# Slot count of the shared 4 KiB work tag, and the order of the softplus correction, in the background stage of the Mamba/conv block

A Trainium2 kernel in Tile, reviewed for correctness before it was run.

## The reference

~~~python
import numpy as np
import jax
import jax.numpy as jnp
def _softmax(x, axis=-1):
    return jax.nn.softmax(x, axis=axis)
def _gelu(x):
    return jax.nn.gelu(x, approximate=True)
def _silu(x):
    return jax.nn.silu(x)
def _sigmoid(x):
    return jax.nn.sigmoid(x)
def _layernorm(x, axis=-1, eps=1e-5):
    m = jnp.mean(x, axis=axis, keepdims=True)
    v = jnp.var(x, axis=axis, keepdims=True)
    return (x - m) / jnp.sqrt(v + eps)
def _scatter_add(tgt, idx, src, axis=0):
    return tgt.at[idx].add(src)
def _segment_sum(src, seg, n):
    return jax.ops.segment_sum(src, seg, n)
kernel_name = 'mk_conv_attn_hybrid_d2_conv_nchw384_bd3b13'
def setup_inputs(seed: int = 0):
    np.random.seed(seed)
    _w = jnp.asarray
    def _rec_inputs():
        import jax
        import jax.numpy as jnp
        _gk = jax.random.key(seed)
        x = -0.0005963 + 1.001 * jax.random.normal(jax.random.fold_in(_gk, 1), (8, 384, 32, 32), jnp.float32)
        return x
    x = _rec_inputs()
    def _L0_conv_setup():
        import jax, jax.numpy as jnp
        import numpy as np
        D_STATE = 16
        D_CONV = 4
        def rmsnorm(x, w, eps=1e-06):
            return x * jax.lax.rsqrt(jnp.mean(x * x, axis=-1, keepdims=True) + eps) * w
        def silu(x):
            return x * jax.nn.sigmoid(x)
        def mamba(x, in_proj_w, conv1d_w, conv1d_b, x_proj_w, dt_proj_w, dt_proj_b, A_log, D_param, out_proj_w):
            B, L, C = x.shape
            dt_rank = dt_proj_w.shape[1]
            xz = jnp.einsum('blc,ec->ble', x, in_proj_w)
            u, z = jnp.split(xz, 2, axis=-1)
            uc = jax.lax.conv_general_dilated(u.transpose(0, 2, 1), conv1d_w[:, None, :], (1,), [(D_CONV - 1, 0)], dimension_numbers=('NCH', 'OIH', 'NCH'), feature_group_count=C)
            u = silu((uc + conv1d_b[None, :, None]).transpose(0, 2, 1))
            x_dbl = jnp.einsum('blc,ec->ble', u, x_proj_w)
            dt, Bm, Cm = jnp.split(x_dbl, [dt_rank, dt_rank + D_STATE], axis=-1)
            delta = jax.nn.softplus(jnp.einsum('blr,dr->bld', dt, dt_proj_w) + dt_proj_b)
            A = -jnp.exp(A_log)
            deltaA = jnp.exp(delta[..., None] * A)
            deltaBu = (delta * u)[..., None] * Bm[:, :, None, :]
            def step(h, inp):
                dA, dBu, c = inp
                h = dA * h + dBu
                return (h, jnp.einsum('bdn,bn->bd', h, c))
            h0 = jnp.zeros((B, C, D_STATE), x.dtype)
            _, ys = jax.lax.scan(step, h0, (deltaA.transpose(1, 0, 2, 3), deltaBu.transpose(1, 0, 2, 3), Cm.transpose(1, 0, 2)))
            y = ys.transpose(1, 0, 2) + u * D_param
            y = y * silu(z)
            return jnp.einsum('bld,od->blo', y, out_proj_w)
        key = jax.random.key(seed)
        ks = jax.random.split(key, 10)
        B, C, H, W = (8, 384, 32, 32)
        dt_rank = 24
        s = 0.02
        f32 = jnp.float32
        return {'x': jax.random.normal(ks[0], (B, C, H, W), f32), 'norm_w': jnp.ones((C,), f32), 'in_proj_w': jax.random.normal(ks[1], (2 * C, C), f32) * s, 'conv1d_w': jax.random.normal(ks[2], (C, D_CONV), f32) * 0.2, 'conv1d_b': jnp.zeros((C,), f32), 'x_proj_w': jax.random.normal(ks[3], (dt_rank + 2 * D_STATE, C), f32) * s, 'dt_proj_w': jax.random.normal(ks[4], (C, dt_rank), f32) * 0.1, 'dt_proj_b': jax.random.uniform(ks[5], (C,), f32, -4.0, -2.0), 'A_log': jnp.log(jnp.tile(jnp.arange(1, D_STATE + 1, dtype=f32), (C, 1))), 'D_param': jnp.ones((C,), f32), 'out_proj_w': jax.random.normal(ks[6], (C, C), f32) * s, 'scale_mod': jnp.full((1,), 0.25, f32), 'dw_w': jax.random.normal(ks[7], (C, 3, 3), f32) * 0.1, 'dw_b': jnp.zeros((C,), f32), 'res_scale': jnp.full((1,), 0.5, f32)}
    _L0_conv_all = _L0_conv_setup()
    _L0_conv_in = {k: v for k, v in _L0_conv_all.items() if k in ('norm_w', 'in_proj_w', 'conv1d_w', 'conv1d_b', 'x_proj_w', 'dt_proj_w', 'dt_proj_b', 'A_log', 'D_param', 'out_proj_w', 'scale_mod', 'dw_w', 'dw_b', 'res_scale', )}
    del _L0_conv_all
    def _L1_attn_setup():
        import jax, jax.numpy as jnp
        import numpy as np
        B, T, C = (4, 2048, 384)
        NUM_HEADS, HEAD_SIZE = (6, 64)
        key = jax.random.key(seed)
        ks = jax.random.split(key, 6)
        s = 1.0 / np.sqrt(C)
        return {'x': jax.random.normal(ks[0], (B, T, C), dtype=jnp.float32), 'Wq': jax.random.normal(ks[1], (C, NUM_HEADS * HEAD_SIZE), dtype=jnp.float32) * s, 'bq': jnp.zeros((NUM_HEADS * HEAD_SIZE,), dtype=jnp.float32), 'Wk': jax.random.normal(ks[2], (C, NUM_HEADS * HEAD_SIZE), dtype=jnp.float32) * s, 'bk': jnp.zeros((NUM_HEADS * HEAD_SIZE,), dtype=jnp.float32), 'Wv': jax.random.normal(ks[3], (C, NUM_HEADS * HEAD_SIZE), dtype=jnp.float32) * s, 'bv': jnp.zeros((NUM_HEADS * HEAD_SIZE,), dtype=jnp.float32), 'Wo': jax.random.normal(ks[4], (NUM_HEADS * HEAD_SIZE, C), dtype=jnp.float32) * s, 'bo': jnp.zeros((C,), dtype=jnp.float32)}
    _L1_attn_all = _L1_attn_setup()
    _L1_attn_in = {k: v for k, v in _L1_attn_all.items() if k in ('Wq', 'bq', 'Wk', 'bk', 'Wv', 'bv', 'Wo', 'bo', )}
    del _L1_attn_all
    def _L1_ffn_setup():
        import jax, jax.numpy as jnp
        import numpy as np
        D_MODEL = 384
        D_FF = 1536
        key = jax.random.key(seed)
        k_x, k1, k2, k3, k4 = jax.random.split(key, 5)
        std = 0.02
        return {'x': jax.random.normal(k_x, (16, 2048, D_MODEL), dtype=jnp.float32), 'c_fc_1': std * jax.random.normal(k1, (1536, 32), dtype=jnp.float32), 'c_fc_2': std * jax.random.normal(k2, (1, 12), dtype=jnp.float32), 'c_proj_1': std * jax.random.normal(k3, (32, 1536), dtype=jnp.float32), 'c_proj_2': std * jax.random.normal(k4, (12, 1), dtype=jnp.float32)}
    _L1_ffn_all = _L1_ffn_setup()
    _L1_ffn_in = {k: v for k, v in _L1_ffn_all.items() if k in ('c_fc_1', 'c_fc_2', 'c_proj_1', 'c_proj_2', )}
    del _L1_ffn_all
    return {
        "x": x,
        "L0_conv_norm_w": _L0_conv_in["norm_w"],
        "L0_conv_in_proj_w": _L0_conv_in["in_proj_w"],
        "L0_conv_conv1d_w": _L0_conv_in["conv1d_w"],
        "L0_conv_conv1d_b": _L0_conv_in["conv1d_b"],
        "L0_conv_x_proj_w": _L0_conv_in["x_proj_w"],
        "L0_conv_dt_proj_w": _L0_conv_in["dt_proj_w"],
        "L0_conv_dt_proj_b": _L0_conv_in["dt_proj_b"],
        "L0_conv_A_log": _L0_conv_in["A_log"],
        "L0_conv_D_param": _L0_conv_in["D_param"],
        "L0_conv_out_proj_w": _L0_conv_in["out_proj_w"],
        "L0_conv_scale_mod": _L0_conv_in["scale_mod"],
        "L0_conv_dw_w": _L0_conv_in["dw_w"],
        "L0_conv_dw_b": _L0_conv_in["dw_b"],
        "L0_conv_res_scale": _L0_conv_in["res_scale"],
        "L1_attn_Wq": _L1_attn_in["Wq"],
        "L1_attn_bq": _L1_attn_in["bq"],
        "L1_attn_Wk": _L1_attn_in["Wk"],
        "L1_attn_bk": _L1_attn_in["bk"],
        "L1_attn_Wv": _L1_attn_in["Wv"],
        "L1_attn_bv": _L1_attn_in["bv"],
        "L1_attn_Wo": _L1_attn_in["Wo"],
        "L1_attn_bo": _L1_attn_in["bo"],
        "L1_ffn_c_fc_1": _L1_ffn_in["c_fc_1"],
        "L1_ffn_c_fc_2": _L1_ffn_in["c_fc_2"],
        "L1_ffn_c_proj_1": _L1_ffn_in["c_proj_1"],
        "L1_ffn_c_proj_2": _L1_ffn_in["c_proj_2"],
    }
def reference(x, L0_conv_norm_w, L0_conv_in_proj_w, L0_conv_conv1d_w, L0_conv_conv1d_b, L0_conv_x_proj_w, L0_conv_dt_proj_w, L0_conv_dt_proj_b, L0_conv_A_log, L0_conv_D_param, L0_conv_out_proj_w, L0_conv_scale_mod, L0_conv_dw_w, L0_conv_dw_b, L0_conv_res_scale, L1_attn_Wq, L1_attn_bq, L1_attn_Wk, L1_attn_bk, L1_attn_Wv, L1_attn_bv, L1_attn_Wo, L1_attn_bo, L1_ffn_c_fc_1, L1_ffn_c_fc_2, L1_ffn_c_proj_1, L1_ffn_c_proj_2):
    import jax
    import jax.numpy as jnp
    def _L0_conv_ref(x, norm_w, in_proj_w, conv1d_w, conv1d_b, x_proj_w, dt_proj_w, dt_proj_b, A_log, D_param, out_proj_w, scale_mod, dw_w, dw_b, res_scale):
        import jax, jax.numpy as jnp
        import numpy as np
        D_STATE = 16
        D_CONV = 4
        def rmsnorm(x, w, eps=1e-06):
            return x * jax.lax.rsqrt(jnp.mean(x * x, axis=-1, keepdims=True) + eps) * w
        def silu(x):
            return x * jax.nn.sigmoid(x)
        def mamba(x, in_proj_w, conv1d_w, conv1d_b, x_proj_w, dt_proj_w, dt_proj_b, A_log, D_param, out_proj_w):
            B, L, C = x.shape
            dt_rank = dt_proj_w.shape[1]
            xz = jnp.einsum('blc,ec->ble', x, in_proj_w)
            u, z = jnp.split(xz, 2, axis=-1)
            uc = jax.lax.conv_general_dilated(u.transpose(0, 2, 1), conv1d_w[:, None, :], (1,), [(D_CONV - 1, 0)], dimension_numbers=('NCH', 'OIH', 'NCH'), feature_group_count=C)
            u = silu((uc + conv1d_b[None, :, None]).transpose(0, 2, 1))
            x_dbl = jnp.einsum('blc,ec->ble', u, x_proj_w)
            dt, Bm, Cm = jnp.split(x_dbl, [dt_rank, dt_rank + D_STATE], axis=-1)
            delta = jax.nn.softplus(jnp.einsum('blr,dr->bld', dt, dt_proj_w) + dt_proj_b)
            A = -jnp.exp(A_log)
            deltaA = jnp.exp(delta[..., None] * A)
            deltaBu = (delta * u)[..., None] * Bm[:, :, None, :]
            def step(h, inp):
                dA, dBu, c = inp
                h = dA * h + dBu
                return (h, jnp.einsum('bdn,bn->bd', h, c))
            h0 = jnp.zeros((B, C, D_STATE), x.dtype)
            _, ys = jax.lax.scan(step, h0, (deltaA.transpose(1, 0, 2, 3), deltaBu.transpose(1, 0, 2, 3), Cm.transpose(1, 0, 2)))
            y = ys.transpose(1, 0, 2) + u * D_param
            y = y * silu(z)
            return jnp.einsum('bld,od->blo', y, out_proj_w)
        B, C, H, W = x.shape
        x_cl = x.transpose(0, 2, 3, 1)
        xn_cl = rmsnorm(x_cl, norm_w)
        x_norm = xn_cl.transpose(0, 3, 1, 2)
        x_flat = xn_cl.reshape(B, H * W, C)
        mparams = (in_proj_w, conv1d_w, conv1d_b, x_proj_w, dt_proj_w, dt_proj_b, A_log, D_param, out_proj_w)
        fwd = mamba(x_flat, *mparams)
        bwd = jnp.flip(mamba(jnp.flip(x_flat, axis=1), *mparams), axis=1)
        g = (fwd + bwd) * scale_mod
        global_feat = g.reshape(B, H, W, C).transpose(0, 3, 1, 2)
        conv = jax.lax.conv_general_dilated(x_norm, dw_w[:, None, :, :], (1, 1), [(1, 1), (1, 1)], dimension_numbers=('NCHW', 'OIHW', 'NCHW'), feature_group_count=C)
        local_feat = jax.nn.sigmoid(conv + dw_b[None, :, None, None]) * x_norm
        return x + res_scale * (global_feat + local_feat)
    def _L1_attn_ref(x, Wq, bq, Wk, bk, Wv, bv, Wo, bo):
        import jax, jax.numpy as jnp
        import numpy as np
        B, T, C = (4, 2048, 384)
        NUM_HEADS, HEAD_SIZE = (6, 64)
        b, t, c = x.shape
        h, d = (NUM_HEADS, HEAD_SIZE)
        q = (x @ Wq + bq).reshape(b, t, h, d)
        k = (x @ Wk + bk).reshape(b, t, h, d)
        v = (x @ Wv + bv).reshape(b, t, h, d)
        scores = jnp.einsum('bthd,bshd->bhts', q, k) / jnp.sqrt(jnp.float32(d))
        causal = jnp.tril(jnp.ones((t, t), dtype=bool))
        scores = jnp.where(causal, scores, -jnp.inf)
        weights = jax.nn.softmax(scores, axis=-1)
        ctx = jnp.einsum('bhts,bshd->bthd', weights, v).reshape(b, t, h * d)
        return ctx @ Wo + bo
    def _L1_ffn_ref(x, c_fc_1, c_fc_2, c_proj_1, c_proj_2):
        import jax, jax.numpy as jnp
        import numpy as np
        D_MODEL = 384
        D_FF = 1536
        w_fc = jnp.kron(c_fc_1, c_fc_2)
        w_proj = jnp.kron(c_proj_1, c_proj_2)
        h = x @ w_fc.T
        h = jax.nn.gelu(h, approximate=False)
        out = h @ w_proj.T
        return out
    def _gn(v, G=32, eps=1e-5):
        B_, C_, H_, W_ = v.shape
        g = v.reshape(B_, G, C_ // G, H_, W_)
        m = jnp.mean(g, axis=(2, 3, 4), keepdims=True)
        s = jnp.var(g, axis=(2, 3, 4), keepdims=True)
        return ((g - m) / jnp.sqrt(s + eps)).reshape(v.shape)
    def _ln_c(v, eps=1e-6):
        m = jnp.mean(v, axis=1, keepdims=True)
        s = jnp.var(v, axis=1, keepdims=True)
        return (v - m) / jnp.sqrt(s + eps)
    def _ln_t(v, eps=1e-5):
        m = jnp.mean(v, axis=-1, keepdims=True)
        s = jnp.var(v, axis=-1, keepdims=True)
        return (v - m) / jnp.sqrt(s + eps)
    def _to_tokens(v):
        B_, C_, H_, W_ = v.shape
        return v.reshape(B_, C_, H_ * W_).transpose(0, 2, 1)
    def _from_tokens(t, like):
        B_, C_, H_, W_ = like.shape
        return t.transpose(0, 2, 1).reshape(B_, C_, H_, W_)
    x = _L0_conv_ref(x, L0_conv_norm_w, L0_conv_in_proj_w, L0_conv_conv1d_w, L0_conv_conv1d_b, L0_conv_x_proj_w, L0_conv_dt_proj_w, L0_conv_dt_proj_b, L0_conv_A_log, L0_conv_D_param, L0_conv_out_proj_w, L0_conv_scale_mod, L0_conv_dw_w, L0_conv_dw_b, L0_conv_res_scale)
    t = _to_tokens(x)
    t = t + _L1_attn_ref(_ln_t(t), L1_attn_Wq, L1_attn_bq, L1_attn_Wk, L1_attn_bk, L1_attn_Wv, L1_attn_bv, L1_attn_Wo, L1_attn_bo)
    t = t + _L1_ffn_ref(_ln_t(t), L1_ffn_c_fc_1, L1_ffn_c_fc_2, L1_ffn_c_proj_1, L1_ffn_c_proj_2)
    x = _from_tokens(t, x)
    return x
_drawn_inputs = setup_inputs
def setup_inputs(seed=0):
    import zlib
    import numpy as np
    out = dict(_drawn_inputs(seed))
    spreads = {'L0_conv_norm_w': (1.0, 0.2),
     'L0_conv_conv1d_b': (0.0, 0.1),
     'L0_conv_D_param': (1.0, 0.2),
     'L0_conv_dw_b': (0.0, 0.1),
     'L1_attn_bq': (0.0, 0.1),
     'L1_attn_bk': (0.0, 0.1),
     'L1_attn_bv': (0.0, 0.1),
     'L1_attn_bo': (0.0, 0.1)}
    factors = {}
    for name, (base, spread) in spreads.items():
        noise = np.random.default_rng([zlib.crc32(name.encode()), seed]).standard_normal(out[name].shape)
        drawn = base * np.exp(spread * noise) if base else spread * noise
        out[name] = jnp.asarray(drawn.astype(out[name].dtype))
    for name, factor in factors.items():
        out[name] = (out[name] * factor).astype(out[name].dtype)
    return out
~~~

## The kernel before

This version deadlocked:

~~~text
DeadlockException: Deadlock detected!
Tile cor_0_0_0_683 (needed by I-684, InstTensorScalarPtr from kernel.py::364) is waiting for a slot of tag 't4' of pool 'bg' (bufs=10); all of that tag's slots are held by de_0_0_0_670, e_0_0_0_669, ln_0_0_0_681, u_0_0_0_400, u_0_0_1_401, u_0_0_2_402, u_0_1_0_403, u_0_1_1_404, u_0_1_2_405, xd_0_0_648.
Tile pd_0_0_2_1_744 (needed by I-745, InstMatmult from kernel.py::84) is waiting for a slot of tag 'm' of pool 'psm' (bufs=3); all of that tag's slots are held by pd_0_0_1_0_705, pd_0_0_1_1_710, pd_0_0_2_0_739.
If the tiles on a line above must be live at the same time, raise bufs= for their tag or give some of them another tag.
  line 792, in kernel: with tile.TileContext(nc) as tc:
~~~

~~~python
from contextlib import ExitStack
import concourse.bass as bass
import concourse.tile as tile
from concourse import mybir
from concourse._compat import with_exitstack
from concourse.masks import make_causal_mask, make_identity
F32 = mybir.dt.float32
BF16 = mybir.dt.bfloat16
AF = mybir.ActivationFunctionType
ALU = mybir.AluOpType
AX = mybir.AxisListType
PSUM = bass.MemoryType.PSUM
DRAM = bass.MemoryType.DRAM
P = 128
B, C, H, W = 8, 384, 32, 32
L = H * W
CT = C // P
HALF = 512
NH = L // HALF
RH = HALF // W
NS = 16
RANK = 24
GC = P // NS
GJ = 4
TAPS = 4
WP = W + 2
PADDED = (H + 2) * WP
XD = RANK + 2 * NS
HEADS, HD = 6, 64
FF = 1536
FT = FF // P
KI, KO = 32, 12
RG = P // KI
COLS = {}
_n = 0
for _name, _w in (
    ("norm_w", 1), ("conv1d_b", 1), ("dt_b", 1), ("D", 1), ("dw_b", 1),
    ("bq", 1), ("bk", 1), ("bo", 1), ("fc2", 1),
    ("conv1d_w", 4), ("dw_w", 9), ("A_log", NS),
):
    COLS[_name] = (_n, _w)
    _n += _w
NCOL = _n
@with_exitstack
def conv_attn_hybrid_kernel(
    ctx: ExitStack,
    tc: tile.TileContext,
    x: bass.AP,
    chan: bass.AP,
    in_wT: bass.AP,
    xp_wT: bass.AP,
    dt_wT: bass.AP,
    out_wT: bass.AP,
    scale_mod: bass.AP,
    res_scale: bass.AP,
    Wq: bass.AP,
    Wk: bass.AP,
    Wv: bass.AP,
    bv: bass.AP,
    Wo: bass.AP,
    fc1T: bass.AP,
    proj1T: bass.AP,
    proj2: bass.AP,
    out: bass.AP,
):
    nc = tc.nc
    const = ctx.enter_context(tc.tile_pool(name="const", bufs=1))
    dram = ctx.enter_context(tc.tile_pool(name="dram", bufs=1, space=DRAM))
    ident = const.tile([P, P], F32, name="ident")
    make_identity(nc, ident)
    ones = const.tile([P, P], F32, name="ones")
    nc.gpsimd.memset(ones, 1.0)
    eps6 = const.tile([P, 1], F32, name="eps6")
    nc.gpsimd.memset(eps6, 1e-6)
    eps5 = const.tile([P, 1], F32, name="eps5")
    nc.gpsimd.memset(eps5, 1e-5)
    cv = const.tile([P, CT, NCOL], F32, name="cv")
    nc.sync.dma_start(cv, chan.rearrange("(c p) k -> p c k", p=P))
    def col(name, c, k=0):
        i = COLS[name][0] + k
        return cv[:, c, i : i + 1]
    x1d = [dram.tile([C, L], F32, name=f"x1d_{b}", tag=f"x1d_{b}") for b in range(B)]
    def mm(out_, lhsT, rhs, first, last):
        nc.tensor.matmul(out_, lhsT=lhsT, rhs=rhs, start=first, stop=last)
    def rsqrt_mean(dst, ssum, eps):
        nc.scalar.activation(dst, ssum, AF.Ln, bias=eps, scale=1.0 / C)
        nc.scalar.activation(dst, dst, AF.Exp, scale=-0.5)
    with ExitStack() as s0:
        w0 = s0.enter_context(tc.tile_pool(name="w0", bufs=1))
        bg = s0.enter_context(tc.tile_pool(name="bg", bufs=2))
        scan = s0.enter_context(tc.tile_pool(name="scan", bufs=1))
        dsc = s0.enter_context(tc.tile_pool(name="dsc", bufs=1, space=DRAM))
        psm = s0.enter_context(tc.tile_pool(name="psm", bufs=3, space=PSUM))
        psb = s0.enter_context(tc.tile_pool(name="psb", bufs=3, space=PSUM))
        psy = s0.enter_context(tc.tile_pool(name="psy", bufs=1, space=PSUM))
        w_in = w0.tile([P, CT, 2 * C], F32, name="w_in")
        nc.sync.dma_start(w_in, in_wT.rearrange("(c p) e -> p c e", p=P))
        w_xp = w0.tile([P, CT, P], F32, name="w_xp")
        nc.gpsimd.memset(w_xp, 0.0)
        xp_w = xp_wT.rearrange("(c p) e -> p c e", p=P)
        for c in range(CT):
            nc.sync.dma_start(w_xp[:, :, c * KI : c * KI + RANK], xp_w[:, :, 0:RANK])
        nc.sync.dma_start(w_xp[:, :, CT * KI : P], xp_w[:, :, RANK:XD])
        w_dt = w0.tile([P, P], F32, name="w_dt")
        for c in range(CT):
            nc.sync.dma_start(w_dt[c * KI : c * KI + RANK, :], dt_wT[:, c * P : (c + 1) * P])
        w_out = w0.tile([P, CT, C], F32, name="w_out")
        nc.sync.dma_start(w_out, out_wT.rearrange("(c p) e -> p c e", p=P))
        res = w0.tile([P, 1], F32, name="res")
        nc.sync.dma_start(res, res_scale.partition_broadcast(P))
        rsm = w0.tile([P, 1], F32, name="rsm")
        nc.sync.dma_start(rsm, scale_mod.partition_broadcast(P))
        nc.vector.tensor_mul(rsm, rsm, res)
        hres = w0.tile([P, 1], F32, name="hres")
        nc.vector.tensor_scalar_mul(hres, res, 0.5)
        hdw = w0.tile([P, CT, 1], F32, name="hdw")
        i0 = COLS["dw_b"][0]
        nc.vector.tensor_scalar_mul(hdw, cv[:, :, i0 : i0 + 1], 0.5)
        a0 = COLS["A_log"][0]
        nA = w0.tile([P, C // GC], F32, name="nA")
        for e in range(GC):
            for j in range(GJ):
                nc.sync.dma_start(
                    nA[e * NS : (e + 1) * NS, :].rearrange("n (a j) -> n a j", j=GJ)[:, :, j],
                    chan.rearrange("(a e j) k -> e j k a", e=GC, j=GJ)[e, j, a0 : a0 + NS, :],
                )
        nc.scalar.activation(nA, nA, AF.Exp)
        nc.vector.tensor_scalar_mul(nA, nA, -1.0)
        dup8 = w0.tile([P, GC, 1], F32, name="dup8")
        dup = w0.tile([P, P], BF16, name="dup")
        nc.vector.tensor_reduce(dup8[:, :, 0], ident.rearrange("p (a e) -> p e a", e=GC), AX.X, ALU.max)
        nc.vector.tensor_copy(dup.rearrange("p (e n) -> p e n", n=NS), dup8.to_broadcast([P, GC, NS]))
        sel = w0.tile([P, GJ, GC, GJ], F32, name="sel")
        nc.gpsimd.memset(sel, 0.0)
        one = w0.tile([P, GC], F32, name="one")
        nc.gpsimd.memset(one, 1.0)
        for base, sign in ((0, 1), (NS - 1, -1)):
            nc.gpsimd.affine_select(
                one, one, pattern=[[-sign * NS, GC]], compare_op=ALU.is_ge, fill=0.0, base=base,
                channel_multiplier=sign,
            )
        for j in range(GJ):
            nc.vector.tensor_copy(sel[:, j, :, j], one)
        eye32 = w0.tile([P, KI], F32, name="eye32")
        nc.vector.tensor_reduce(eye32, ident.rearrange("p (a m) -> p m a", m=KI), AX.X, ALU.max)
        NG = C // KI
        wc = []
        for d in range(2):
            tap = w0.tile([P, NG], F32, name=f"tap_{d}")
            for k in range(TAPS):
                i = COLS["conv1d_w"][0] + (TAPS - 1 - k if d else k)
                nc.sync.dma_start(tap[k * KI : (k + 1) * KI, :], chan.rearrange("(g p) k -> k p g", p=KI)[i])
            w = w0.tile([P, NG, KI], F32, name=f"wc_{d}")
            nc.vector.tensor_mul(
                w, eye32.unsqueeze(1).to_broadcast([P, NG, KI]), tap.unsqueeze(2).to_broadcast([P, NG, KI])
            )
            wc.append(w)
        R3 = 3 * KI
        tap2 = w0.tile([P, 3, NG], F32, name="tap2")
        for dx in range(3):
            for dy in range(3):
                i = COLS["dw_w"][0] + dy * 3 + dx
                nc.sync.dma_start(
                    tap2[dx * KI : (dx + 1) * KI, dy, :], chan.rearrange("(g p) k -> k p g", p=KI)[i]
                )
        wd = w0.tile([P, 3, NG, KI], F32, name="wd")
        for dy in range(3):
            nc.vector.tensor_mul(
                wd[0:R3, dy], eye32[0:R3].unsqueeze(1).to_broadcast([R3, NG, KI]),
                tap2[0:R3, dy, :].unsqueeze(2).to_broadcast([R3, NG, KI]),
            )
        def d32(name, n=B):
            return [dsc.tile([C, L], F32, name=f"{name}_{b}", tag=f"{name}_{b}") for b in range(n)]
        usd = d32("usd")
        zd = d32("zd")
        based = d32("based")
        ygd = d32("ygd")
        urd = [dsc.tile([C, L + 6], F32, name=f"urd_{b}", tag=f"urd_{b}") for b in range(2)]
        xpd = [dsc.tile([C, PADDED], F32, name=f"xpd_{b}", tag=f"xpd_{b}") for b in range(2)]
        ded = [[dsc.tile([C, L], F32, name=f"ded_{b}_{d}", tag=f"ded_{b}_{d}") for d in range(2)] for b in range(B)]
        dusd = [
            [dsc.tile([3, C, L], BF16, name=f"dusd_{b}_{d}", tag=f"dusd_{b}_{d}") for d in range(2)]
            for b in range(B)
        ]
        bcd = [[dsc.tile([2 * NS, L], F32, name=f"bcd_{b}_{d}", tag=f"bcd_{b}_{d}") for d in range(2)] for b in range(B)]
        zero = w0.tile([P, CT, 3], F32, name="zero")
        nc.gpsimd.memset(zero, 0.0)
        for i in range(2):
            for o in (0, L + 3):
                nc.sync.dma_start(
                    urd[i].rearrange("(c p) t -> p c t", p=P)[:, :, o : o + 3], zero
                )
        def t4(name):
            return bg.tile([P, L], F32, tag="t4", name=name, bufs=10)
        def ps(name):
            return psm.tile([P, HALF], F32, tag="m", name=name)
        def grid(t):
            return t.rearrange("p (r w) -> p r w", w=W)
        def half(hf):
            return slice(hf * HALF, (hf + 1) * HALF)
        def chans(c):
            return slice(c * P, (c + 1) * P)
        def inside(t, c, hf):
            return t[:, c].rearrange("p (h w) -> p h w", w=WP)[:, 1 + hf * RH : 1 + (hf + 1) * RH, 1 : 1 + W]
        class Later:
            def __init__(self):
                self.at, self.queue = 0, []
            def put(self, *args):
                self.queue.append((self.at + 2, args))
            def step(self):
                self.at += 1
                while self.queue and self.queue[0][0] <= self.at:
                    nc.sync.dma_start(*self.queue.pop(0)[1])
            def flush(self):
                while self.queue:
                    nc.sync.dma_start(*self.queue.pop(0)[1])
        later = Later()
        def inputs(b):
            xp = bg.tile([P, CT, PADDED], F32, tag="x14", name=f"xp_{b}", bufs=1)
            xg = xp.rearrange("p c (h w) -> p c h w", w=WP)
            xt, sq = [], []
            for c in range(CT):
                t = t4(f"xt_{b}_{c}")
                nc.sync.dma_start(t, x[b, chans(c)].rearrange("p h w -> p (h w)"))
                xt.append(t)
            nc.gpsimd.memset(xg[:, :, 0 : H + 2 : H + 1, :], 0.0)
            nc.gpsimd.memset(xg[:, :, 1 : H + 1, 0 : W + 2 : W + 1], 0.0)
            yield 3
            for c in range(CT):
                t = t4(f"sq_{b}_{c}")
                nc.scalar.activation(t, xt[c], AF.Square)
                sq.append(t)
                yield 1
            pss = []
            for hf in range(NH):
                t = ps(f"pss_{b}_{hf}")
                for c in range(CT):
                    mm(t, ones, sq[c][:, half(hf)], c == 0, c == CT - 1)
                pss.append(t)
                yield 2.6
            for t in pss:
                rsqrt_mean(t, t, eps6)
            yield 2
            for hf in range(NH):
                for c in range(CT):
                    nc.vector.scalar_tensor_tensor(
                        inside(xp, c, hf), grid(xt[c][:, half(hf)]), col("norm_w", c), grid(pss[hf]),
                        ALU.mult, ALU.mult,
                    )
                yield 2
            for c in range(CT):
                later.put(xpd[b % 2][chans(c)], xp[:, c])
            for m in range(CT):
                ut = t4(f"ut_{b}_{m}")
                for hf in range(NH):
                    pu = ps(f"pu_{b}_{m}_{hf}")
                    for c in range(CT):
                        mm(grid(pu), w_in[:, c, chans(m)], inside(xp, c, hf), c == 0, c == CT - 1)
                    nc.scalar.copy(ut[:, half(hf)], pu)
                    yield 2.6
                later.put(urd[b % 2][chans(m), 3 : 3 + L], ut)
            zs = []
            for m in range(CT):
                z = t4(f"z_{b}_{m}")
                for hf in range(NH):
                    pz = ps(f"pz_{b}_{m}_{hf}")
                    for c in range(CT):
                        mm(grid(pz), w_in[:, c, C + m * P : C + (m + 1) * P], inside(xp, c, hf), c == 0, c == CT - 1)
                    nc.scalar.copy(z[:, half(hf)], pz)
                    yield 2.6
                zs.append(z)
            later.flush()
            us = [[t4(f"u_{b}_{d}_{c}") for c in range(CT)] for d in range(2)]
            HT = HALF + 3
            for c in range(CT):
                for hf in range(NH):
                    ct = bg.tile([P, GJ, HT], F32, tag="t8", name=f"ct_{b}_{c}_{hf}")
                    src = urd[b % 2][chans(c)].rearrange("(g p) t -> p g t", p=KI)
                    for k in range(TAPS):
                        o = hf * HALF + k
                        nc.sync.dma_start(ct[k * KI : (k + 1) * KI], src[:, :, o : o + HT])
                    if c == 0 and hf == 0:
                        for z in zs:
                            nc.scalar.activation(z, z, AF.Silu)
                        for m in range(CT):
                            later.put(zd[b][chans(m)], zs[m])
                        yield 5
                    for d in range(2):
                        pc = ps(f"pc_{b}_{c}_{hf}_{d}")
                        for g in range(RG):
                            mm(
                                pc[g * KI : (g + 1) * KI, :], wc[d][:, c * RG + g, :],
                                ct[:, g, 3 * d : 3 * d + HALF], True, True,
                            )
                        nc.scalar.activation(us[d][c][:, half(hf)], pc, AF.Identity, bias=col("conv1d_b", c))
                        yield 1
            for d in range(2):
                for c in range(CT):
                    nc.scalar.activation(us[d][c], us[d][c], AF.Silu)
            yield 7
            yield from local(b, xp)
            for d in range(2):
                yield from steps_of(b, d, us)
        def local(b, xp):
            HW = (RH + 2) * WP
            for c in range(CT):
                xr = t4(f"xr_{b}_{c}")
                nc.sync.dma_start(xr, x[b, chans(c)].rearrange("p h w -> p (h w)"))
                for hf in range(NH):
                    dt_ = bg.tile([P, GJ, HW], F32, tag="t10", name=f"dt_{b}_{c}_{hf}")
                    src = xpd[b % 2][chans(c)].rearrange("(g p) t -> p g t", p=KI)
                    for dx in range(3):
                        o = hf * RH * WP + dx
                        nc.sync.dma_start(dt_[dx * KI : (dx + 1) * KI, :, 0 : HW - 2], src[:, :, o : o + HW - 2])
                    yield 0.5
                    pw = ps(f"pw_{b}_{c}_{hf}")
                    for dy in range(3):
                        for g in range(RG):
                            rhs = dt_[0:R3, g, dy * WP : (dy + RH) * WP].rearrange("p (r w) -> p r w", w=WP)
                            mm(
                                grid(pw[g * KI : (g + 1) * KI, :]), wd[0:R3, dy, c * RG + g, :], rhs[:, :, 0:W],
                                dy == 0, dy == 2,
                            )
                    nc.scalar.activation(pw, pw, AF.Tanh, scale=0.5, bias=hdw[:, c, :])
                    yield 2.6
                    nc.vector.scalar_tensor_tensor(
                        grid(pw), grid(pw), 1.0, inside(xp, c, hf), ALU.add, ALU.mult
                    )
                    nc.vector.scalar_tensor_tensor(
                        xr[:, half(hf)], pw, hres, xr[:, half(hf)], ALU.mult, ALU.add
                    )
                    yield 1.3
                later.put(based[b][chans(c)], xr)
        def steps_of(b, d, us):
            xd = t4(f"xd_{b}_{d}")
            for hf in range(NH):
                px = ps(f"px_{b}_{d}_{hf}")
                for c in range(CT):
                    mm(px, w_xp[:, c, :], us[d][c][:, half(hf)], c == 0, c == CT - 1)
                nc.scalar.copy(xd[:, half(hf)], px)
                yield 2.6
            later.put(bcd[b][d], xd[CT * KI : P, :])
            if d == 0:
                for c in range(CT):
                    t = t4(f"us_{b}_{c}")
                    nc.gpsimd.tensor_add(t, us[0][c], us[1][c])
                    later.put(usd[b][chans(c)], t)
                    yield 2.3
            for c in range(CT):
                n = f"{b}_{d}_{c}"
                e, de = t4(f"e_{n}"), t4(f"de_{n}")
                r = slice(c * KI, c * KI + RANK)
                for hf in range(NH):
                    pd = ps(f"pd_{n}_{hf}")
                    mm(pd, w_dt[r, :], xd[r, half(hf)], True, True)
                    nc.scalar.activation(e[:, half(hf)], pd, AF.Abs, bias=col("dt_b", c))
                    nc.scalar.activation(de[:, half(hf)], pd, AF.Relu, bias=col("dt_b", c))
                    yield 1.4
                nc.scalar.activation(e, e, AF.Exp, scale=-1.0)
                ln = t4(f"ln_{n}")
                nc.scalar.activation(ln, e, AF.Ln, bias=ones[:, 0:1])
                yield 2
                cor = t4(f"cor_{n}")
                nc.vector.tensor_scalar(cor, e, 1.0, 1.0, ALU.add, ALU.subtract)
                yield 1
                nc.gpsimd.tensor_sub(cor, e, cor)
                yield 2.3
                nc.gpsimd.tensor_add(de, de, cor)
                yield 2.3
                nc.gpsimd.tensor_add(de, de, ln)
                to = ded[b][d].rearrange("(c a r) t -> r c a t", a=KI, r=RG)
                for r in range(RG):
                    later.put(to[r, c], de[r * KI : (r + 1) * KI])
                yield 2.3
                du = us[d][c]
                nc.gpsimd.tensor_mul(du, de, du)
                yield 2.3
                for k in range(3):
                    part = bg.tile([P, L], BF16, tag="t2", name=f"part_{n}_{k}")
                    nc.scalar.copy(part, du)
                    later.put(dusd[b][d][k, chans(c)], part)
                    yield 1
                    if k < 2:
                        nc.gpsimd.tensor_sub(du, du, part)
                        yield 2.3
        def finish_image(b):
            yg = []
            for c in range(CT):
                t = t4(f"yg_{b}_{c}")
                nc.sync.dma_start(t, ygd[b][chans(c)])
                yg.append(t)
            yield 3
            for m in range(CT):
                xo = t4(f"xo_{b}_{m}")
                nc.sync.dma_start(xo, based[b][chans(m)])
                yield 0.5
                for hf in range(NH):
                    pg = ps(f"pg_{b}_{m}_{hf}")
                    for c in range(CT):
                        mm(pg, w_out[:, c, chans(m)], yg[c][:, half(hf)], c == 0, c == CT - 1)
                    nc.vector.scalar_tensor_tensor(
                        xo[:, half(hf)], pg, rsm, xo[:, half(hf)], ALU.mult, ALU.add
                    )
                    yield 2.6
                later.put(x1d[b][chans(m)], xo)
        class Beside:
            def __init__(self, *gens):
                self.gens, self.done, self.total = list(gens), 0.0, None
            def one(self):
                while self.gens:
                    w = next(self.gens[0], None)
                    if w is not None:
                        self.done += w
                        return True
                    self.gens.pop(0)
                return False
            def upto(self, amount):
                while self.done < amount and self.one():
                    pass
            def finish(self):
                while self.one():
                    later.step()
        NSTEP = CT * 2 * GJ * RG
        tiles = {}
        def parts(k):
            b, s = divmod(k, NSTEP)
            return b, s // (2 * GJ * RG), s // (GJ * RG) % 2, s // RG % GJ, s % RG
        def load(k):
            b, c, d, j, r = parts(k)
            if r == 0:
                du3 = tiles["du3", k // RG] = scan.tile([P, L], BF16, tag="du3", name=f"du3_{k}", bufs=4)
                src = dusd[b][d][:, chans(c)].rearrange("k (r e j) t -> k r j e t", r=RG, e=GC)
                for q in range(RG):
                    nc.sync.dma_start(du3[q * KI : q * KI + 3 * GC], src[:, q, j])
            dA = tiles["dA", k] = scan.tile([P, L], F32, tag="dA", name=f"dA_{k}", bufs=6)
            src = ded[b][d][chans(c)].rearrange("(e g) t -> g e t", e=GC)[j * RG + r]
            nc.sync.dma_start(dA, src.unsqueeze(1).to_broadcast([GC, NS, L]))
        def load_bc(b, d):
            t = tiles["bc", b, d] = scan.tile([P, 2, L], F32, tag=f"bc{d}", name=f"bc_{b}_{d}")
            for k in range(2):
                nc.sync.dma_start(
                    t[:, k, :], bcd[b][d][k * NS : (k + 1) * NS, :].unsqueeze(0).to_broadcast([GC, NS, L])
                )
        def decay(k):
            b, c, d, j, r = parts(k)
            g = c * (P // GC) + r * GJ + j
            nc.scalar.activation(tiles["dA", k], tiles["dA", k], AF.Exp, scale=nA[:, g : g + 1])
        def spread(k):
            b, c, d, j, r = parts(k)
            rr = slice(r * KI, r * KI + 3 * GC)
            for hf in (1, 0) if d else (0, 1):
                t = tiles["b", k, hf] = psb.tile([P, HALF], F32, tag="b", name=f"b_{k}_{hf}")
                mm(t, dup[rr, :], tiles["du3", k // RG][rr, half(hf)], True, True)
        def recur(k):
            b, c, d, j, r = parts(k)
            h = tiles["h", k] = scan.tile([P, L], F32, tag="h", name=f"h_{k}", bufs=6)
            dA, bc = tiles.pop(("dA", k)), tiles["bc", b, d]
            rev = slice(None, None, -1) if d else slice(None)
            order = (1, 0) if d else (0, 1)
            bs = {hf: tiles.pop(("b", k, hf)) for hf in order}
            for hf in order:
                nc.vector.tensor_mul(bs[hf], bs[hf], bc[:, 0, half(hf)])
            for hf in order:
                at = HALF if d else HALF - 1
                first = 0.0 if hf == order[0] else h[:, at : at + 1]
                nc.vector.tensor_tensor_scan(
                    h[:, half(hf)][:, rev], dA[:, half(hf)][:, rev], bs[hf][:, rev], first, ALU.mult, ALU.add
                )
            nc.gpsimd.tensor_mul(h, h, bc[:, 1, :])
        def sums(k):
            b, c, d, j, r = parts(k)
            if d == 0 and j == 0:
                tiles["y"] = psy.tile([P, NH, HALF], F32, tag="y", name=f"y_{b}_{c}")
            y = tiles["y"]
            hs = [tiles.pop(("h", k - RG + 1 + q)) for q in range(RG)]
            for hf in range(NH):
                for q in range(RG):
                    mm(
                        y[q * KI : (q + 1) * KI, hf, :], sel[:, j].rearrange("p e i -> p (e i)"),
                        hs[q][:, half(hf)], d == 0 and j == 0, d == 1 and j == GJ - 1,
                    )
        def load_gate(k):
            b, c, d, j, r = parts(k)
            tiles["us"] = scan.tile([P, L], F32, tag="us", name=f"yt_{b}_{c}")
            nc.sync.dma_start(tiles["us"], usd[b][chans(c)])
            tiles["zt"] = scan.tile([P, L], F32, tag="zt", name=f"zt_{b}_{c}")
            nc.sync.dma_start(tiles["zt"], zd[b][chans(c)])
        def gate(k):
            b, c, d, j, r = parts(k)
            t, y = tiles["us"], tiles["y"]
            nc.vector.scalar_tensor_tensor(
                t, t, col("D", c), y.rearrange("p a t -> p (a t)"), ALU.mult, ALU.add
            )
            nc.gpsimd.tensor_mul(t, t, tiles["zt"])
            later.put(ygd[b][chans(c)], t)
        NK = B * NSTEP
        PER_C = 2 * GJ * RG
        with tc.manual_schedule():
            beside = Beside(inputs(0))
            beside.finish()
            later.flush()
            for d in range(2):
                load_bc(0, d)
            for k in range(6):
                load(k)
            for k in range(2):
                decay(k)
            spread(0)
            for k in range(NK + 6):
                b, s = divmod(k, NSTEP)
                if k < NK:
                    if s == 0:
                        gens = ([inputs(b + 1)] if b + 1 < B else []) + ([finish_image(b - 1)] if b else [])
                        beside = Beside(*gens)
                        amount = (330 if b + 1 < B else 0) + (20 if b else 0)
                    if b + 1 < B and s == NSTEP - 8:
                        load_bc(b + 1, 0)
                    if b and s == 6:
                        load_bc(b, 1)
                if 6 <= k + 5 < NK:
                    load(k + 5)
                if k + 2 < NK:
                    decay(k + 2)
                if k + 1 < NK:
                    spread(k + 1)
                if k < NK:
                    recur(k)
                if 2 <= k < NK + 2 and (k - 2) % RG == RG - 1:
                    sums(k - 2)
                if 4 <= k < NK + 4 and (k - 4) % PER_C == PER_C - 1:
                    gate(k - 4)
                if k < NK and s % PER_C == PER_C - 12:
                    load_gate(k)
                later.step()
                if k < NK:
                    beside.upto(amount * (s + 1 - 2) / (NSTEP - 16))
                    if s == NSTEP - 9:
                        beside.finish()
                        later.flush()
            later.flush()
            beside = Beside(finish_image(B - 1))
            beside.finish()
            later.flush()
    w1 = ctx.enter_context(tc.tile_pool(name="w1", bufs=1))
    tok = ctx.enter_context(tc.tile_pool(name="tok", bufs=2))
    att = ctx.enter_context(tc.tile_pool(name="att", bufs=2))
    sm = ctx.enter_context(tc.tile_pool(name="sm", bufs=6))
    psp_ = ctx.enter_context(tc.tile_pool(name="psp", bufs=3, space=PSUM))
    psc_ = ctx.enter_context(tc.tile_pool(name="psc", bufs=2, space=PSUM))
    wts = {}
    for name, src in (("q", Wq), ("k", Wk), ("v", Wv), ("o", Wo)):
        wts[name] = w1.tile([P, CT, C], F32, name=f"w_{name}")
        nc.sync.dma_start(wts[name], src.rearrange("(c p) e -> p c e", p=P))
    bvb = w1.tile([P, C], F32, name="bvb")
    nc.sync.dma_start(bvb, bv.partition_broadcast(P))
    w_fc1 = w1.tile([P, FT // RG, P], F32, name="w_fc1")
    for r in range(RG):
        nc.sync.dma_start(
            w_fc1[r * KI : (r + 1) * KI], fc1T.rearrange("i (a r e) -> r i a e", r=RG, e=P)[r]
        )
    w_p1 = w1.tile([P, FT, KI], F32, name="w_p1")
    nc.sync.dma_start(w_p1, proj1T.rearrange("(f p) i -> p f i", p=P))
    neg = w1.tile([P, P], F32, name="neg")
    make_causal_mask(nc, neg, mask_val=-1e30)
    kr1 = w1.tile([P, CT, RG, KI], F32, name="kr1")
    for c in range(CT):
        nc.vector.tensor_scalar_mul(kr1[:, c], ones.rearrange("p (r i) -> p r i", i=KI), col("fc2", c))
        for base, sign in ((c * P, 1), (KO - 1 - c * P, -1)):
            nc.gpsimd.affine_select(
                kr1[:, c], kr1[:, c], pattern=[[0, RG], [-sign * KO, KI]], compare_op=ALU.is_ge, fill=0.0,
                base=base, channel_multiplier=sign,
            )
    kr2 = w1.tile([P, C], F32, name="kr2")
    nc.sync.dma_start(kr2, proj2.partition_broadcast(P))
    for r in range(RG):
        k2 = kr2[r * KI : (r + 1) * KI]
        for base, sign in ((0, 1), (KO - 1, -1)):
            nc.gpsimd.affine_select(
                k2, k2, pattern=[[sign, C]], compare_op=ALU.is_ge, fill=0.0, base=base,
                channel_multiplier=-sign * KO,
            )
    def pair(name):
        return psp_.tile([P, 2, HALF], F32, tag="s", name=name)
    def wide(name):
        return pair(name).rearrange("p a t -> p (a t)")
    def halves():
        return [slice(hf * HALF, (hf + 1) * HALF) for hf in range(NH)]
    def layernorm(dst, src, n):
        pm = wide(f"pm_{n}")
        for hs in halves():
            for c in range(CT):
                mm(pm[:, hs], ones, src[:, c, hs], c == 0, c == CT - 1)
        for c in range(CT):
            nc.vector.scalar_tensor_tensor(dst[:, c, :], pm, -1.0 / C, src[:, c, :], ALU.mult, ALU.add)
        pv = wide(f"pv_{n}")
        sqs = []
        for c in range(CT):
            sq = att.tile([P, L], F32, tag="w4k", name=f"lsq_{n}_{c}", bufs=5)
            nc.scalar.activation(sq, dst[:, c, :], AF.Square)
            sqs.append(sq)
        for hs in halves():
            for c in range(CT):
                mm(pv[:, hs], ones, sqs[c][:, hs], c == 0, c == CT - 1)
        rs = att.tile([P, L], F32, tag="w4k", name=f"lrs_{n}", bufs=5)
        rsqrt_mean(rs, pv, eps5)
        for c in range(CT):
            nc.gpsimd.tensor_mul(dst[:, c, :], dst[:, c, :], rs)
    def start(b):
        x1 = tok.tile([P, CT, L], F32, tag="x1", name=f"x1_{b}")
        nc.sync.dma_start(x1, x1d[b].rearrange("(c p) t -> p c t", p=P))
        xn = tok.tile([P, CT, L], F32, tag="xn", name=f"xn_{b}")
        layernorm(xn, x1, f"a{b}")
        qT = tok.tile([P, CT, L], F32, tag="qT", name=f"qT_{b}", bufs=1)
        kT = tok.tile([P, CT, L], F32, tag="kT", name=f"kT_{b}", bufs=1)
        v = tok.tile([P, L // P, C], F32, tag="v", name=f"v_{b}", bufs=1)
        for m in range(CT):
            for w, dst in (("q", qT), ("k", kT)):
                pq = wide(f"p{w}_{b}_{m}")
                for hs in halves():
                    for c in range(CT):
                        mm(pq[:, hs], wts[w][:, c, m * P : (m + 1) * P], xn[:, c, hs], c == 0, c == CT - 1)
                if w == "q":
                    nc.vector.tensor_scalar(
                        dst[:, m, :], pq, col("bq", m), HD**-0.5, ALU.add, ALU.mult
                    )
                else:
                    nc.scalar.activation(dst[:, m, :], pq, AF.Identity, bias=col("bk", m))
        for t in range(L // P):
            pv = psc_.tile([P, HALF], F32, tag="c", name=f"pvv_{b}_{t}")
            for c in range(CT):
                mm(pv[:, 0:C], xn[:, c, t * P : (t + 1) * P], wts["v"][:, c, :], c == 0, c == CT - 1)
            nc.vector.tensor_add(v[:, t, :], pv[:, 0:C], bvb)
        return x1, qT, kT, v
    def attend(b, hp, hf, qT, kT, v, cT):
        pc = psc_.tile([P, HALF], F32, tag="c", name=f"pc_{b}_{hp}_{hf}")
        nq = HALF // P
        n = f"{b}_{hp}_{hf}"
        top, bottom = slice(0, HD), slice(HD, P)
        pT = att.tile([P, 2, (hf + 1) * nq, nq, P], F32, tag=f"pT{hf}", name=f"pT_{n}", bufs=1)
        for qi in range(nq):
            i = hf * nq + qi
            nk = (i + 1) * P
            segs = [(k0, min(nk, k0 + HALF)) for k0 in range(0, nk, HALF)]
            ss = []
            nmax = sm.tile([P, 2, 2], F32, tag="nmax", name=f"nmax_{n}_{qi}")
            for g, (k0, k1) in enumerate(segs):
                s = pair(f"s_{n}_{qi}_{g}")
                ss.append(s)
                diag = k1 == nk
                for hh, r in enumerate((top, bottom)):
                    mm(s[:, hh, 0 : k1 - k0], qT[r, hp, i * P : nk], kT[r, hp, k0:k1], True, not diag)
                if diag:
                    for hh in range(2):
                        mm(s[:, hh, i * P - k0 : k1 - k0], ident, neg, False, True)
                nc.vector.tensor_reduce(nmax[:, g, :], s[:, :, 0 : k1 - k0], AX.X, ALU.max, negate=True)
            if len(segs) > 1:
                nc.vector.tensor_tensor(nmax[:, 0, :], nmax[:, 0, :], nmax[:, 1, :], ALU.min)
            den = sm.tile([P, 2, 2], F32, tag="den", name=f"den_{n}_{qi}")
            p = att.tile([P, 2, L], F32, tag="w8k", name=f"p_{n}_{qi}", bufs=2)
            for hh in range(2):
                for g, (k0, k1) in enumerate(segs):
                    nc.scalar.activation(
                        p[:, hh, k0:k1], ss[g][:, hh, 0 : k1 - k0], AF.Exp, bias=nmax[:, 0, hh : hh + 1],
                        accum_out=den[:, g, hh : hh + 1],
                    )
            if len(segs) > 1:
                nc.vector.tensor_add(den[:, 0, :], den[:, 0, :], den[:, 1, :])
            nc.vector.reciprocal(den[:, 0, :], den[:, 0, :])
            for hh in range(2):
                nc.gpsimd.tensor_scalar(
                    p[:, hh, 0:nk], p[:, hh, 0:nk], den[:, 0, hh : hh + 1], 1.0, ALU.mult, ALU.mult
                )
                for j0 in range(0, i + 1, 4):
                    j1 = min(i + 1, j0 + 4)
                    t = psc_.tile([P, 4, P], F32, tag="c", name=f"t_{n}_{hh}_{qi}_{j0}")
                    for j in range(j0, j1):
                        nc.tensor.transpose(t[:, j - j0, :], p[:, hh, j * P : (j + 1) * P], ident)
                    if j0 == 0:
                        nc.vector.tensor_copy(pT[:, hh, j0:j1, qi, :], t[:, 0 : j1 - j0, :])
                    else:
                        nc.scalar.copy(pT[:, hh, j0:j1, qi, :], t[:, 0 : j1 - j0, :])
        nj = (hf + 1) * nq
        for j in range(nj):
            q0 = max(0, j - hf * nq)
            for hh, r in enumerate((top, bottom)):
                head = 2 * hp + hh
                mm(
                    pc[r, q0 * P : HALF],
                    v[:, j, head * HD : (head + 1) * HD],
                    pT[:, hh, j, q0:nq, :].rearrange("p q t -> p (q t)"),
                    j == 0,
                    j == nj - 1,
                )
        nc.scalar.copy(cT[:, hp, hf * HALF : (hf + 1) * HALF], pc)
    def project(b, x1, cT):
        for m in range(CT):
            po = wide(f"po_{b}_{m}")
            for hs in halves():
                for c in range(CT):
                    mm(po[:, hs], wts["o"][:, c, m * P : (m + 1) * P], cT[:, c, hs], c == 0, c == CT - 1)
            nc.vector.scalar_tensor_tensor(x1[:, m, :], po, col("bo", m), x1[:, m, :], ALU.add, ALU.add)
    def feed_forward(b, x1):
        xn = tok.tile([P, CT, L], F32, tag="xn", name=f"xn2_{b}")
        layernorm(xn, x1, f"f{b}")
        y = att.tile([P, L], F32, tag="y", name=f"y_{b}", bufs=1)
        py = wide(f"pyf_{b}")
        for hs in halves():
            for c in range(CT):
                mm(py[:, hs], kr1[:, c].rearrange("p r i -> p (r i)"), xn[:, c, hs], c == 0, c == CT - 1)
        nc.vector.tensor_copy(y, py)
        z = att.tile([P, L], F32, tag="y2", name=f"zf_{b}", bufs=1)
        for hf, hs in enumerate(halves()):
            pz = psc_.tile([P, HALF], F32, tag="c", name=f"pzf_{b}_{hf}")
            for a in range(FT // RG):
                for r0 in range(0, RG, 2):
                    ph = pair(f"ph_{b}_{hf}_{a}_{r0}")
                    for r in (r0, r0 + 1):
                        rows_ = slice(r * KI, (r + 1) * KI)
                        mm(ph[:, r - r0, :], w_fc1[rows_, a, :], y[rows_, hs], True, True)
                    g = att.tile([P, 2, HALF], F32, tag="w4k", name=f"g_{b}_{hf}_{a}_{r0}", bufs=5)
                    nc.scalar.activation(g, ph, AF.Gelu)
                    for r in (r0, r0 + 1):
                        mm(
                            pz[r * KI : (r + 1) * KI, :], w_p1[:, a * RG + r, :], g[:, r - r0, :], a == 0,
                            a == FT // RG - 1,
                        )
            nc.vector.tensor_copy(z[:, hs], pz)
        ob = out[b].rearrange("(c p) h w -> c p (h w)", p=P)
        for m in range(CT):
            pe = wide(f"pe_{b}_{m}")
            for hs in halves():
                mm(pe[:, hs], kr2[:, m * P : (m + 1) * P], z[:, hs], True, True)
            nc.vector.tensor_add(x1[:, m, :], pe, x1[:, m, :])
            nc.sync.dma_start(ob[m], x1[:, m, :])
    for b in range(B):
        x1, qT, kT, v = start(b)
        cT = tok.tile([P, CT, L], F32, tag="xn", name=f"cT_{b}")
        for hp in range(HEADS // 2):
            for hf in range(NH):
                attend(b, hp, hf, qT, kT, v, cT)
        project(b, x1, cT)
        feed_forward(b, x1)
def _layout(i):
    import numpy as np
    g = {k: np.asarray(a) for k, a in i.items()}
    l0, at, ff = "L0_conv_", "L1_attn_", "L1_ffn_"
    cols = {
        "norm_w": g[l0 + "norm_w"],
        "conv1d_b": g[l0 + "conv1d_b"],
        "dt_b": g[l0 + "dt_proj_b"],
        "D": g[l0 + "D_param"],
        "dw_b": g[l0 + "dw_b"],
        "bq": g[at + "bq"],
        "bk": g[at + "bk"],
        "bo": g[at + "bo"],
        "fc2": np.tile(g[ff + "c_fc_2"].reshape(-1), KI),
        "conv1d_w": g[l0 + "conv1d_w"],
        "dw_w": g[l0 + "dw_w"].reshape(C, 9),
        "A_log": g[l0 + "A_log"],
    }
    chan = np.concatenate([cols[k].reshape(C, w) for k, (_, w) in COLS.items()], axis=1)
    return {
        "x": g["x"],
        "chan": chan,
        "in_wT": g[l0 + "in_proj_w"].T,
        "xp_wT": g[l0 + "x_proj_w"].T,
        "dt_wT": g[l0 + "dt_proj_w"].T,
        "out_wT": g[l0 + "out_proj_w"].T,
        "scale_mod": g[l0 + "scale_mod"],
        "res_scale": g[l0 + "res_scale"],
        "Wq": g[at + "Wq"],
        "Wk": g[at + "Wk"],
        "Wv": g[at + "Wv"],
        "bv": g[at + "bv"],
        "Wo": g[at + "Wo"],
        "fc1T": g[ff + "c_fc_1"].T,
        "proj1T": g[ff + "c_proj_1"].T,
        "proj2": np.tile(g[ff + "c_proj_2"].reshape(-1), KI),
    }
_OUT = ((B, C, H, W), "float32")
def kernel(**inputs):
    import numpy as np
    import concourse.bacc as bacc
    from concourse.bass_utils import run_bass_kernel_spmd
    nc = bacc.Bacc("TRN2", target_bir_lowering=False, num_devices=1)
    arrays, args = {}, []
    for name, a in _layout(inputs).items():
        a = np.ascontiguousarray(a)
        arrays[f"in_{name}"] = a
        args.append(nc.dram_tensor(f"in_{name}", a.shape, mybir.dt.from_np(a.dtype), kind="ExternalInput").ap())
    args.append(nc.dram_tensor("out_0", _OUT[0], mybir.dt.from_np(np.dtype(_OUT[1])), kind="ExternalOutput").ap())
    with tile.TileContext(nc) as tc:
        conv_attn_hybrid_kernel(tc, *args)
    r = run_bass_kernel_spmd(nc, [arrays], core_ids=[0])
    return r.results[0]["out_0"]
~~~

## The change

The first layer runs the selective scan of one image while a generator prepares the next image and finishes the previous one. All 4 KiB work tiles of that generator share tag `t4`. The change gives the tag 12 slots instead of 10 and adds `ln` into `de` before `cor` is written, so `ln` is dead by the time the correction tile needs a slot. The softplus value `relu(x) + ln(1+e) + (e - ((1+e)-1))` is kept, only summed in another order.

~~~diff
--- before.py
+++ after.py
@@ -190,9 +190,9 @@
                 nc.sync.dma_start(
                     urd[i].rearrange("(c p) t -> p c t", p=P)[:, :, o : o + 3], zero
                 )
         def t4(name):
-            return bg.tile([P, L], F32, tag="t4", name=name, bufs=10)
+            return bg.tile([P, L], F32, tag="t4", name=name, bufs=12)
         def ps(name):
             return psm.tile([P, HALF], F32, tag="m", name=name)
         def grid(t):
             return t.rearrange("p (r w) -> p r w", w=W)
@@ -359,16 +359,15 @@
                 nc.scalar.activation(e, e, AF.Exp, scale=-1.0)
                 ln = t4(f"ln_{n}")
                 nc.scalar.activation(ln, e, AF.Ln, bias=ones[:, 0:1])
                 yield 2
+                nc.gpsimd.tensor_add(de, de, ln)
                 cor = t4(f"cor_{n}")
                 nc.vector.tensor_scalar(cor, e, 1.0, 1.0, ALU.add, ALU.subtract)
-                yield 1
+                yield 2.3
                 nc.gpsimd.tensor_sub(cor, e, cor)
                 yield 2.3
                 nc.gpsimd.tensor_add(de, de, cor)
-                yield 2.3
-                nc.gpsimd.tensor_add(de, de, ln)
                 to = ded[b][d].rearrange("(c a r) t -> r c a t", a=KI, r=RG)
                 for r in range(RG):
                     later.put(to[r, c], de[r * KI : (r + 1) * KI])
                 yield 2.3
~~~

## The check

The check is the build for the chip, then a run in the instruction-level simulator with its race detector on. The run must end, and the outputs must be finite and agree with the reference within bounds. The ways it can end:

A. it passes
B. a data race: two accesses to the same memory (SBUF, PSUM or DRAM) that nothing orders, a PSUM bank conflict among them
C. a semaphore race: a wait that different increments can meet, or an increment or clear that is not ordered with a wait and can change what the wait sees
D. deadlock or hang: instructions wait on each other for ever, whether the build finds the cycle, the simulator stops, or the run times out
E. NaN or inf turns up in an output or on the way
F. wrong values: finite, but they differ from the reference by more than the check allows
G. a read of memory that was never written or still holds another tile's data, or an access out of bounds
H. the build refuses the kernel: no space, an operand or instruction that the hardware rules do not allow, or a check of the builder such as low-precision accumulation
I. the chip stops the program with an error

## The review, before the run

**Slots of `t4` (the earlier deadlock).** At `cor` the live tiles in program order are six `u`, `xd`, `e`, `de` and `cor`, ten in all. `ln` is already read by the moved `nc.gpsimd.tensor_add(de, de, ln)`.

Stores deferred by `Later` add to this.
- During image 0, `finish()` steps after every segment, so no `us_` tile is still waiting for its store at `ln`.
- In the main loop one step is worth 330/80 = 4.125 or 350/80 = 4.375 units, and a store is issued two steps after its put.
- At `e`/`de`, `us_0` was put 6.9 units earlier, so all three `us_` may be pending: 9 + 3 = 12.
- At `ln`, `us_0` is 9.7 units old and gone: 10 + 2 = 12.
- At `cor`: 10 + 1 = 11.

It fits exactly.

**Other tags.**
- `t2` has two slots. `part_2` can precede the store of `part_0` in program order, since 6.6 units may cross only one step. That store sits on the sync queue behind `load(k+6)`, which needs only `recur(k)`, so there is no cycle.
- `dA` holds k..k+5 in 6 slots, and `h` peaks at 6.
- The second tile of `spread(k+1)` waits on `recur(k)`, which needs nothing later from TensorE.
- `y` is freed by `gate` at step 3 mod 32, before `sums` at step 5 mod 32.

**Space.** Const about 1.6 KB, `w0` about 25.2 KB, `bg` about 103.2 KB and `scan` 81.9 KB give about 211.9 KB with 32-byte padding. The Trainium skill ("SBUF — State Buffer") gives about 208 KiB usable, which is 212,992 bytes. It fits by about 1 KB. Padding to 128 bytes would overflow slightly, so some risk remains. PSUM is 3 + 3 + 2 = 8 banks.

**Layouts.** Checked and safe:
- `ct` reads end at 1030 = L + 6.
- `dt_` reads end at column 609 of the 610 written.
- Unwritten rows of `w_dt` and `du3` are never read.
- The channel permutation of `ded` matches `load` and `nA`.
- The `y` groups lie in separate quadrants, each with its own start.

**Numerics.** Adding `ln` before `cor` changes only rounding.

**DRAM scratch order, the least trusted place.** `ygd[b][chans(c)]` is written by `gate` through `later.put` and read by `finish_image(b)`. The tracker orders a read after writes that precede it in the code, so the trace order must be right.

For images 1 to 6, `finish_image(b-1)` runs after `inputs(b+1)`, which is about 246 units, or past step 55. That is safe. For b = 7 there is no `inputs(8)`, so `gens` is only `[finish_image(6)]` and `amount` is 20.

`beside.upto(amount * (s + 1 - 2) / (NSTEP - 16))` gives 0 at s = 1 and 0.25 at s = 2. With `done` = 0.0, the first segment runs at s = 2. It issues `nc.sync.dma_start(t, ygd[b][chans(c)])` for all three c of image 6.

The gate for image 6, c = 2 fires when `(k - 4) % PER_C == PER_C - 1`. That means k - 4 = 671, so k = 675, which is s = 3 of image 7. Its store leaves the queue at s = 4.

So `ygd_6` rows 256..383 are loaded two steps before their only write. The later store becomes a write-after-read, properly ordered, so this is neither a race nor a cycle. Chunks 0 and 1 are already written, and the build need not object.

`ygd_6` has no other writer, so those bytes were never written by then and the simulator holds NaN there. `yg_6_2` enters every `pg_6_*` accumulation, so `xo`, `x1d[6]` and the whole of image 6 become NaN. The previous version stopped at the build and never reached this. The final `finish_image(B - 1)` comes after a flush and is fine.

The fault could instead be reported as a read of unwritten memory, but here the never-written bytes of `ygd_6`, a float32 DRAM tile, read as NaN rather than being refused as unwritten.

Chances: A 6%, B 2%, C 1%, D 8%, E 56%, F 5%, G 14%, H 7%, I 1%.

Forecast: E.

## The result

The version produced NaN or inf.

~~~text
NonfiniteError: ygd_6_233 has 131072 nan elements, 100%
~~~

## The repair

A later version passed the same check. Against the failing version:

~~~diff
--- before.py
+++ after.py
@@ -532,7 +532,7 @@
                     load_gate(k)
                 later.step()
                 if k < NK:
-                    beside.upto(amount * (s + 1 - 2) / (NSTEP - 16))
+                    beside.upto(amount * (s - 7) / (NSTEP - 20))
                     if s == NSTEP - 9:
                         beside.finish()
                         later.flush()
~~~

## Why

**The fault.** The last image's background list leaves out the generator that had delayed the same kind of read during images 1 to 6. The pacing line then lets that read be issued before the write it depends on.

`ygd[6]` is written only in `gate`, through `later.put(ygd[b][chans(c)], t)`. It is read only in `finish_image(6)`, by `nc.sync.dma_start(t, ygd[b][chans(c)])` for all three chunks in one segment.

Counting the write:
- `NSTEP` is 3·2·4·4 = 96, so image 6 covers k = 576 to 671.
- `PER_C` is 32. The gate of its last chunk needs k − 4 = 671, so it is traced at k = 675, which is s = 3 of image 7.
- `put` marks the store due two `step()` calls later. The calls at k = 675 and 676 supply them, so the store is issued at k = 676, s = 4.

Counting the read:
- At b = 7 there is no `inputs(8)`, so `gens` is `[finish_image(6)]` and `amount` is 20.
- `beside.upto(amount * (s + 1 - 2) / (NSTEP - 16))` allows −0.25 at s = 0, 0 at s = 1 and 0.25 at s = 2.
- `done` starts at 0.0, so the first segment runs at s = 2, k = 674. It loads all three chunks.

Chunk 2 is therefore loaded two trips before its store appears in the code. Dependencies follow code order, so the store becomes a later write after a read and nothing makes the load wait for it. `ygd_6` has a tag of its own with one buffer and no other writer. The simulator fills never-written memory with NaN.

The message agrees: `ygd_6_233 has 131072 nan elements, 100%`. 131072 is 128·1024, one chunk of the three in a `[C, L]` tile.

For images 1 to 6, `inputs(b + 1)` stands first in the list and takes about 246 units. `finish_image(b - 1)` then begins near s = 58, long after s = 4. Image 7's own finish follows a `later.flush()`.

**What the printed change had to do with it.** Nothing. `bufs=12` and the earlier `tensor_add(de, de, ln)` took away the build's deadlock, and the pacing line was the same before. The deadlock had kept the kernel from running at all.

**The repair.** It replaces the line with `beside.upto(amount * (s - 7) / (NSTEP - 20))`. The budget is 0 at s = 7 and 20/76 ≈ 0.26 at s = 8, so the load is traced at k = 680, after the store at k = 676. It now comes later in code order and becomes an ordinary read after write, which Tile makes wait. This is a cure, and the later version passed the same check.

The numerator does it. The divisor, 76 in place of 80, only sets how fast the budget grows after that: the full amount is reached at s = 83 instead of s = 81. It has no part in removing the NaN.

The cure rests on a margin of trips. No code ties the start of `finish_image` to the last store of `ygd`. Starting it only after that store has been issued would say so directly (not run).

**Not settled.** The message names the tensor but neither the chunk nor the instruction. Chunk 2 and the load follow from the count above. The run stopped there, so the spread of NaN into `x1d[6]` was not seen.

## On a chip

Yes, it would do harm: the load would fetch whatever those DRAM bytes held before, and since `pg_6_*` sums over all three chunks, every channel of image 6 would be computed from them, and would be wrong, with or without NaN, unless they happened to hold the right values already. This rests on the code, which never writes or clears that part of `ygd_6` before the load; what the bytes would hold on a chip is not shown.

## The review in hindsight

The review named the cause and the letter. The deciding step was to treat the last image apart from images 1 to 6: "For b = 7 there is no `inputs(8)`, so `gens` is only `[finish_image(6)]` and `amount` is 20." It then put both sides on one trip count: the load at s = 2, the gate at s = 3 and its store at s = 4.

It also separated the outcomes correctly. The late store is an ordered write after read, hence no race and no cycle, and the never-written bytes of `ygd_6`, a float32 DRAM tile, are NaN rather than a read refused as unwritten. The size in the message, one chunk of 128 by 1024, fits its claim about rows 256 to 383.

Its further claim that "`xo`, `x1d[6]` and the whole of image 6 become NaN" was not seen, because the tool stopped at `ygd_6` itself. The slot and space counts that it called tight were enough for the build to go through.

## What to carry to other kernels

When software-pipelined code feeds background work from a list, trace the first and last trips separately: a generator missing from the list can remove the delay that kept a read behind its write. Put the read and the write of each scratch buffer on one trip count, including the lag of any deferred store queue. Tile orders accesses as the code issues them, so a read traced before its write gets no wait, and the outcome can be unwritten or stale data rather than a race report. After a deadlock is cured, check the code that the build had never let run.
